# Flamingo layer: gated cross-attention, then a gated top-two mixture of experts

A Trainium2 kernel in raw Bass, and a series of changes to it. Each change is traced through the code, then its result is given.

The kernel uses raw engine queues ordered by named semaphores. A software pipeline over the `B` sequences runs on every queue: each `step(t, ...)` holds one stage per sequence, at offsets from `N_AT` to `D_AT`, and a sequence's last stage is GpSimd scattering two normalized rows per token into `xs_dram` through rings of `NX` slots. `tiles` then walks `NT` expert tiles of 128 rows: SP loads `xt`, TensorE and ScalarE run the two-layer expert, VectorE adds the bias into `y_s`, and GpSimd scatters `y_s` to `y_dram` at the rows in `dest`. At the end SP loads both choices into `yc` in `NC` chunks of `CH` sequences. In each chunk VectorE adds the gated rows to the first half of `x_all`, TensorE and ScalarE do the second half with the diagonal matrices `diag`, and SP stores the chunk.

## The inputs

The reference program's inputs, by name, type and shape:

~~~text
x: float32 [32, 128, 128]
ctx_1024: float32 [32, 128, 128]
g_xattn: float32 [1]
g_ffn: float32 [1]
L0_xattn_w_out: float32 [128, 128]
L0_xattn_b_out: float32 [128]
L0_ffn_Wg: float32 [128, 8]
L0_ffn_W1: float32 [8, 128, 512]
L0_ffn_b1: float32 [8, 512]
L0_ffn_W2: float32 [8, 512, 128]
L0_ffn_b2: float32 [8, 128]
~~~

## The kernel

This version passes the check below. Parts that the changes do not touch are left out, as marked.

~~~python
from contextlib import ExitStack
import concourse.bass as bass
from concourse import mybir
F32 = mybir.dt.float32
BF16 = mybir.dt.bfloat16
I32 = mybir.dt.int32
U32 = mybir.dt.uint32
ALU = mybir.AluOpType
ACT = mybir.ActivationFunctionType
AX = mybir.AxisListType
P = 128
HD = 8
LN_EPS = 1e-5
GATE_EPS = 1e-9
def flamingo_layer(nc, x, ctx, g_xattn, g_ffn, w_out, b_out, Wg, W1, b1, W2, b2, out):
    B, S, D = x.shape
    E = Wg.shape[1]
    FF = W1.shape[2]
    T = B * S
    K = 2
    CAP = 2 * K * T // E
    H = D // HD
    G = 4
    J = H // G
    KQ = 4
    NX = 8
    SCALE = 1.0 / float(D) ** 0.5
    NF = FF // P
    MID = T
    REGION = 2 * T + P
    PAD_ROW = E * REGION
    NT = K * T // P + E - 1
    NI, NV = NT // 4, NT % 4
    assert NV == 3 and NT * P > K * T + (E - 1) * (P - 1) and S == P and D == P
    ROW = D + 1
    NZ = K * T // (4 * P)
    assert NZ == 3 * 5 + 1
    CH = 4
    CHUNKS = (0, 2, 8, 14, 20, 26, B)
    NC = B // CH
    xs_dram = nc.dram_tensor("expert_rows", [PAD_ROW + P, ROW], F32, kind="Internal").ap()
    y_dram = nc.dram_tensor("choice_rows", [K * T, D], F32, kind="Internal").ap()
    with ExitStack() as es:
        def sb(name, shape, dt=F32):
            return es.enter_context(nc.sbuf_tensor(name, shape, dt))
        def sem(name):
            return es.enter_context(nc.semaphore(name))
        S_ALL = es.enter_context(nc.psum_tensor("max_scores", [P, 1024], F32))
        E_ALL = es.enter_context(nc.psum_tensor("main_scores", [P, 2048], F32))
        M0 = es.enter_context(nc.psum_tensor("mixed0", [P, 512], F32))
        M1 = es.enter_context(nc.psum_tensor("mixed1", [P, 512], F32))
        S_BANK = [S_ALL[:, 512 * i:512 * i + 512] for i in range(2)]
        E_BANK = [E_ALL[:, 512 * i:512 * i + 512] for i in range(4)]
# ... lines 54 to 78 left out
        ED = FF + D + NF
# ... lines 80 to 142 left out
        tile_r3 = sb("tile_r3", [1, NT])
        tile_r4 = sb("tile_r4", [1, NT])
        expert_tab = sb("expert_tab", [1, NT], I32)
        row_tab = sb("row_tab", [1, NT], I32)
        pad_tab = sb("pad_tab", [1, E], I32)
        xt = sb("xt", [P, 4, ROW])
        dest = sb("dest", [P, 4, 1], U32)
        xtT = sb("xtT", [P, 2, P])
        ex_cur = sb("ex_cur", [P, 4, ED])
        hT = sb("hT", [P, 2, NF, P])
        y_s = sb("y_s", [P, 4, D])
        yc = sb("yc", [P, K, B, D])
        diag = sb("diag", [P, K, B // 2, P])
        kT_high = kT[:, :, :].rearrange("p u k -> p (u k)").bitcast(BF16).rearrange("p (u k two) -> p u k two", u=KQ, two=2)[:, :, :, 1]
        qT_high = qT[:, :, :, :].rearrange("p u j q -> p (u j q)").bitcast(BF16).rearrange("p (u j q two) -> p u j q two", u=KQ, j=J, two=2)[:, :, :, :, 1]
        QK_T = M0[:, 0:2 * P]
        PLACE, CARRY = M0[:, 0:2 * E], M0[:, 2 * E:4 * E]
        O_T = M0[:, 2 * P:4 * P].rearrange("p (x k) -> p x k", k=16)
        O_ALL = M1[:, 0:2 * P]
        A_T, X_T, MAX_T = M1[:, 0:P], M1[:, P:2 * P], M1[:, 256:256 + P // 2].bitcast(BF16)
        PROJ, LOGIT = M0[:, 64:64 + D], M0[:, 192:192 + E]
        X_BANK, H_BANK, Y_BANK = S_BANK, E_BANK[0:2], E_BANK[2:4]
        iota_done, const_done, chain = sem("iota_done"), sem("const_done"), sem("chain")
        pool_const = sem("pool_const")
        gate_loaded, w_loaded, moe_loaded = sem("gate_loaded"), sem("w_loaded"), sem("moe_loaded")
# ... lines 168 to 187 left out
        gexp_ready, gexp_done = sem("gexp_ready"), sem("gexp_done")
        pad_tab_done = sem("pad_tab_done")
        table_done, pads_out = sem("table_done"), sem("pads_out")
        xt_loaded = [sem(f"xt_loaded{v}") for v in range(4)]
        xt_psum, xtT_ready, ex_ready, dest_ready = sem("xt_psum"), sem("xtT_ready"), sem("ex_ready"), sem("dest_ready")
        h_psum, hT_ready, y_psum = sem("h_psum"), sem("hT_ready"), sem("y_psum")
        y_ready = [sem(f"y_ready{v}") for v in range(4)]
        y_out = [sem(f"y_out{v}") for v in range(4)]
        yc_loaded = [sem(f"yc_loaded{k}") for k in range(NC)]
        gates_done = sem("gates_done")
        first_added, fin_done = sem("first_added"), sem("fin_done")
        act_fin_done = sem("act_fin_done")
        diag_done, sum_psum = sem("diag_done"), sem("sum_psum")
        stored = sem("stored")
        def at(s, scale=1, plus=0):
            return s * scale + plus
        def wait(eng, semaphore, value):
            if isinstance(value, int) and value < 1:
                return
            eng.wait_ge(semaphore, value)
        def wait_alone(eng, semaphore, value):
            eng.wait_ge(const_done, 1)
            eng.wait_ge(semaphore, value)
        def cols(s, width=P):
            return slice(s * width, s * width + width)
        def chunk_due(s):
            return CHUNKS.index(s) if s in CHUNKS[:-1] else None
        N_AT, X_AT, A_AT, M_AT, B_AT, P_AT, Q_AT, C_AT, W_AT, R_AT, K_AT, D_AT = 2, 1, 0, -1, -3, -4, -5, -6, -7, -8, -9, -10
        def pipeline(step):
            for t in range(-N_AT, B - D_AT):
                step(t, *[t + k if 0 <= t + k < B else None for k in (N_AT, X_AT, A_AT, M_AT, B_AT, P_AT, Q_AT, C_AT, W_AT, R_AT, K_AT, D_AT)])
        PREP_AT = 0
        def gone(t, stage):
            return max(0, min(B, t + stage))
        def write_pads(eng, experts):
            eng.wait_ge(pad_tab_done, 1)
            ends = [eng.value_load(pad_tab[0:1, e:e + 1], min_val=0, max_val=PAD_ROW) for e in experts]
            for u in range(NX):
                eng.wait_ge(row_out[u], 32 * (B // NX))
            for r in ends:
                eng.dma_start(xs_dram[bass.ds(r, P), :], pad[:, :]).then_inc(pads_out, 16)
        def tiles(eng, early, front, back):
            def turn(i, v, end=4 + 2):
                for part, k in ((early, 2), (front, 1), (back, 0)):
                    if v + k < end:
                        part(i + (v + k) // 4, (v + k) % 4)
            early(0, 0)
            early(0, 1)
            front(0, 0)
            for v in range(4):
                turn(0, v)
            with eng.Fori(1, NI) as i:
                for v in range(4):
                    turn(i, v)
            for v in range(NV):
                turn(NI, v, NV)
        block = es.enter_context(nc.Block())
        @block.sync
        def _(sp):
# ... lines 247 to 250 left out
            def load_sequences(k):
                part = slice(CHUNKS[k], CHUNKS[k + 1])
                sp.dma_start(xa[:, part, :], xv[:, part, :]).then_inc(x_loaded[k], 16)
                sp.dma_start(ca[:, part, :], cv[:, part, :]).then_inc(ctx_loaded[k], 16)
# ... lines 255 to 268 left out
            def side_transfer(k):
                pair = slice(k // 2 * 2, k // 2 * 2 + 2)
                if k < E and k % 2 == 0:
                    sp.dma_start(ex_sb[:, pair, 0:FF], w1v[:, pair, :]).then_inc(moe_loaded, 16)
                elif k < E:
                    sp.dma_start(w2s[:, pair], w2v[:, pair]).then_inc(moe_loaded, 16)
                elif k == E:
                    sp.dma_start(ex_sb[:, :, FF:FF + D], b2.partition_broadcast(P)).then_inc(moe_loaded, 16)
                elif k <= E + NZ:
                    sp.dma_start(zrows[k - E - 1], zeros[:, :]).then_inc(zeroed, 16)
            sp.wait_ge(pool_const, 1)
            def step(t, n, x, a, m, b, p, q, c, w, r, k, d):
                if a is not None and a >= 2:
                    sp.wait_ge(qkT_ready, a)
                    side_transfer(a - 2)
            pipeline(step)
            sp.dma_start(xs_dram[PAD_ROW:PAD_ROW + P, :], pad[:, :]).then_inc(pads_out, 16)
            write_pads(sp, range(0, E, 2))
            sp.wait_ge(table_done, 1)
            first_rows = [sp.value_load(row_tab[0:1, v:v + 1], min_val=0, max_val=PAD_ROW) for v in range(4)]
            sp.wait_ge(pads_out, 16 * (E + 1))
            for v in range(4):
                sp.dma_start(xt[:, v, :], xs_dram[bass.ds(first_rows[v], P), :]).then_inc(xt_loaded[v], 16)
            def load_tile(i, v):
                t = i * 4 + v
                wait(sp, xt_psum, t - 3)
                wait(sp, dest_ready, t - 3)
                r = sp.value_load(row_tab[0:1, bass.ds(t, 1)], min_val=0, max_val=PAD_ROW)
                sp.dma_start(xt[:, v, :], xs_dram[bass.ds(r, P), :]).then_inc(xt_loaded[v], 16)
            with sp.Fori(1, NI) as i:
                for v in range(4):
# ... lines 300 to 302 left out
            for v in range(4):
                sp.wait_ge(y_out[v], 16 * (NI + (v < NV)))
            yv = y_dram[0:K * T, :].rearrange("(c p b) d -> c p b d", c=K, p=P)
            for k in range(NC):
                for c in range(K):
                    sp.dma_start(yc[:, c, CH * k:CH * k + CH, :], yv[c, :, CH * k:CH * k + CH, :]).then_inc(yc_loaded[k], 16)
            ov = out.rearrange("b s d -> s b d")
            for k in range(NC):
                sp.wait_ge(fin_done, CH // 2 * (k + 1))
                sp.wait_ge(act_fin_done, k + 1)
                sp.dma_start(ov[:, CH * k:CH * k + CH, :], xa[:, CH * k:CH * k + CH, :]).then_inc(stored, 16)
            sp.wait_ge(stored, 16 * NC)
        @block.gpsimd
        def _(pool):
# ... lines 317 to 319 left out
            nc.gpsimd.iota(lane_i[:, :], [[-1, J]], base=P, channel_multiplier=1)
            nc.gpsimd.memset(neg_half[:, :], -0.5).then_inc(iota_done, 1)
            nc.gpsimd.memset(negmax[:, :, :, :], 0.0).then_inc(negmax_clear, 1)
            def constants():
                for j in range(2):
                    nc.gpsimd.memset(values[:, :, :, j, :, 16 * (1 - j):16 * (2 - j)], 0.0)
                    nc.gpsimd.memset(values[:, :, :, j, :, 16 * j + HD:16 * j + 16], 1.0)
                nc.gpsimd.iota(ids[:, :, :], [[1, B], [T, 2]], base=0, channel_multiplier=B)
                nc.gpsimd.iota(pair_i[:, :, :], [[-1, E], [1, E]], base=0, channel_multiplier=0)
                nc.gpsimd.iota(tile_i[:, :], [[1, NT]], base=0, channel_multiplier=0, allow_small_or_imprecise_dtypes=True)
                nc.gpsimd.iota(pad[:, D:D + 1].bitcast(I32), [[0, 1]], base=K * T, channel_multiplier=1)
                nc.gpsimd.memset(pad[:, 0:D], 0.0)
                nc.gpsimd.memset(every[:, 0, :], 1.0)
                nc.gpsimd.memset(every[:, 1, :], -1.0)
                for t in (carry[:, 1, :], carry0[:, :]):
                    nc.gpsimd.iota(t.rearrange("p (k e) -> p k e", k=2), [[-1, 2], [REGION, E]], base=MID, channel_multiplier=0,
                                   allow_small_or_imprecise_dtypes=True)
                nc.gpsimd.memset(zeros[:, :], 0.0).then_inc(pool_const, 1)
            def step(t, n, x, a, m, b, p, q, c, w, r, k, d):
                if d is not None:
                    pool.wait_ge(slot_done, at(d, 1, 1))
                    pool.wait_ge(ids_done, at(d, 1, 1))
                    pool.wait_ge(xn2_ready, at(d, 1, 1))
                    for i in range(2):
                        nc.gpsimd.indirect_dma_start(
                            xs_dram, bass.IndirectOffsetOnAxis(ap=slot_i[:, d % NX, i:i + 1], axis=0),
                            xrow[:, d % NX, i, :], None).then_inc(row_out[d % NX], 16)
                if b is not None:
                    if b == 0:
                        pool.wait_ge(prep_done, 3)
                    pool.wait_ge(xn_ready, at(b, 1, 1))
                    nc.gpsimd.tensor_tensor(x_all[:, cols(b)], x_all[:, cols(b)], bias_out[:, :], ALU.add).then_inc(xb_done, 1)
                if b is not None:
                    if b == 0:
                        pool.wait_ge(pool_const, 1)
                    if chunk_due(b) is not None:
                        pool.wait_ge(ctx_loaded[chunk_due(b)], 16)
                    wait(pool, o_ready, at(b, 1, -1))
                    by_strip = ctx_all[:, cols(b)].rearrange("p (g s j d) -> p s g j d", g=G, s=2, j=2)
                    for j in range(2):
                        last = nc.gpsimd.tensor_copy(values[:, b % 2, :, j, :, 16 * j:16 * j + HD], by_strip[:, :, :, j, :])
                    last.then_inc(values_ready, 1)
                if n is not None:
                    pool.wait_ge(ln1_var, at(n, 1, 1))
                    nc.gpsimd.tensor_tensor(rstd1[:, n % 2:n % 2 + 1], ve1[:, n % 2:n % 2 + 1], neg_half[:, :],
                                            ALU.pow).then_inc(ln1_rstd, 1)
                if c is not None:
                    wait(pool, row_out[c % NX], c // NX * 32)
                    nc.gpsimd.tensor_copy(xrow[:, c % NX, :, D:D + 1].bitcast(I32),
                                          ids[:, c:c + 1, :].rearrange("p b k -> p (b k)").unsqueeze(2)).then_inc(ids_done, 1)
                    pool.wait_ge(ln2_var, at(c, 1, 1))
                    nc.gpsimd.tensor_tensor(rstd2[:, c % 2:c % 2 + 1], ve2[:, c % 2:c % 2 + 1], neg_half[:, :],
                                            ALU.pow).then_inc(ln2_rstd, 1)
                if t == PREP_AT:
                    constants()
            pipeline(step)
            pool.wait_ge(gates_done, 1)
            for k in range(NC):
                for c in range(K):
                    for u in range(CH // 2):
                        q = CH * k + CH // 2 + u
                        last = nc.gpsimd.tensor_scalar(diag[:, c, CH // 2 * k + u, :], ident[:, :], gw[:, c, q:q + 1], None, ALU.mult)
            last.then_inc(diag_done, 1)
            pool.wait_ge(zeroed, 16 * NZ)
            last_row = pool.snap(K * T - 1)
            def scatter_tile(i, v):
                wait_alone(pool, y_ready[v], i)
                nc.gpsimd.indirect_dma_start(y_dram, bass.IndirectOffsetOnAxis(ap=dest[:, v, :], axis=0), y_s[:, v, :],
                                             None, bounds_check=last_row, oob_is_err=False).then_inc(y_out[v], 16)
            with pool.Fori(1, NI + 1) as i:
                for v in range(4):
                    scatter_tile(i, v)
            for v in range(NV):
                scatter_tile(NI + 1, v)
        @block.scalar
        def _(act):
            act.wait_ge(gate_loaded, 32)
            nc.scalar.activation(tanh_g[:, :], gates[:, :], ACT.Tanh).then_inc(tanh_done, 1)
            def step(t, n, x, a, m, b, p, q, c, w, r, k, d):
                if b is not None:
                    act.wait_ge(m_psum, at(b, 1, 1))
                    wait(act, attnT_psum, gone(t + 1, C_AT))
                    wait(act, xn2T_psum, gone(t + 1, R_AT))
                    wait(act, e_ready, at(b, G, -G))
                    nc.scalar.copy(mT[:, b % 2, :], MAX_T).then_inc(mT_ready, 1)
                if c is not None:
                    act.wait_ge(attnT_psum, at(c, 1, 1))
                    wait(act, xn2T_psum, gone(t + 1, R_AT))
                    wait(act, proj_ready, at(c, 1, -1))
                    nc.scalar.copy(aT[:, c % 2, :], A_T).then_inc(aT_ready, 1)
                if r is not None:
                    act.wait_ge(xn2T_psum, at(r, 1, 1))
                    wait(act, logit_ready, at(r, 1, -1))
                    nc.scalar.copy(xn2T[:, r % 2, :], X_T).then_inc(xn2T_ready, 1)
                if a is not None:
                    if a == 0:
                        act.wait_ge(const_done, 1)
                    act.wait_ge(qkT_psum, at(a, 1, 1))
                    wait(act, e_ready, at(a, G, (1 - KQ) * G))
                    nc.scalar.copy(kT[:, a % KQ, :], QK_T[:, P:2 * P])
                    for j in range(J):
                        last = nc.scalar.activation(qT[:, a % KQ, j, :], QK_T[:, 0:P], ACT.Copy, scale=head_mask[:, j:j + 1])
                    last.then_inc(qkT_ready, 1)
                if b is not None:
                    for g in range(2):
                        act.wait_ge(e_ready, at(b, G, 2 * g + 2))
                        if g == 0:
                            wait(act, o_ready, at(b, 1, -1))
                        nc.scalar.activation(probs[:, b % 2, 2 * g:2 * g + 2, :].rearrange("p g k -> p (g k)"),
                                             E_ALL[:, 1024 * g:1024 * g + 1024], ACT.Exp, scale=SCALE).then_inc(exp_done, 2)
                if p is not None:
                    act.wait_ge(o_ready, at(p, 1, 1))
                    wait(act, oT_psum, at(p, 1, -1))
                    nc.scalar.copy(oS[:, p % 2, :], O_ALL).then_inc(oS_ready, 1)
            pipeline(step)
            write_pads(act, range(1, E, 2))
            act.wait_ge(gexp_ready, 1)
            nc.scalar.activation(texp[:, :, :], tdiff[:, :, :], ACT.Exp).then_inc(gexp_done, 1)
            def gelu(i, v):
                t = i * 4 + v
                act.wait_ge(h_psum, t + 1)
                wait(act, y_psum, t - 1)
                for c in range(NF):
                    last = nc.scalar.activation(hT[:, v % 2, c, :], H_BANK[v % 2][:, c * P:c * P + P], ACT.Gelu,
                                                bias=ex_cur[:, v, FF + D + c:FF + D + c + 1])
                last.then_inc(hT_ready, 1)
            for v in range(4):
                gelu(0, v)
# ... lines 448 to 452 left out
            for k in range(NC):
                s = CH * k + CH // 2
                act.wait_ge(sum_psum, k + 1)
                nc.scalar.copy(x_all[:, s * D:(s + CH // 2) * D], E_BANK[k % 4][:, 0:CH // 2 * D]).then_inc(act_fin_done, 1)
        @block.tensor
        def _(pe):
            pe.wait_ge(const_done, 1)
            def prepare():
                pe.wait_ge(w_loaded, 64)
                pe.wait_ge(wout_ordered, 1)
                nc.tensor.transpose(E_BANK[0][:, 0:P], wout_p[:, :], ident[:, :]).then_inc(woutT_psum, 1)
                nc.tensor.transpose(E_BANK[1][:, 0:E * NF], b1_rows[:, :], ident[0:E * NF, 0:E * NF]).then_inc(b1T_psum, 1)
            def step(t, n, x, a, m, b, p, q, c, w, r, k, d):
                if t == PREP_AT + 1:
# ... lines 467 to 469 left out
                def max_scores(s, h):
                    if s is None:
                        return
                    pe.wait_ge(qkT_ready, at(s, 1, 1))
                    wait(pe, max_done, at(s, 2, h))
                    for j in range(J):
                        for g in (2 * h, 2 * h + 1):
                            strip = slice(32 * g, 32 * g + 32)
                            last = nc.tensor.matmul(S_BANK[g % 2][:, j * P:j * P + P], qT_high[strip, s % KQ, j, :],
                                                    kT_high[strip, s % KQ, :], start=True, stop=True)
                    last.then_inc(s_ready, 1)
# ... lines 481 to 491 left out
                wait(pe, x1_done, gone(t, C_AT))
                wait(pe, lg_done, gone(t, R_AT))
                wait(pe, carry_done, gone(t, K_AT))
                if a is not None:
                    if chunk_due(a) is not None:
# ... lines 497 to 499 left out
                    nc.tensor.transpose(QK_T[:, 0:P], xn[:, a % 2, :], ident[:, :])
                    nc.tensor.transpose(QK_T[:, P:2 * P], ctx_all[:, cols(a)], ident[:, :]).then_inc(qkT_psum, 1)
                if b is not None:
                    wait(pe, exp_done, at(b, G))
# ... lines 504 to 508 left out
                    for j in range(J):
                        for g in range(G):
# ... lines 511 to 513 left out
                            if j == J - 1:
                                last.then_inc(e_ready, 1)
                max_scores(m, 1)
                wait(pe, qkT_ready, gone(t + 1, A_AT))
                if c is not None:
                    pe.wait_ge(aT_ready, at(c, 1, 1))
                    nc.tensor.matmul(PROJ, aT[:, c % 2, :], woutT[:, :], start=True, stop=True).then_inc(proj_ready, 1)
                if r is not None:
                    pe.wait_ge(xn2T_ready, at(r, 1, 1))
                    nc.tensor.matmul(LOGIT, xn2T[:, r % 2, :], wg_sb[:, :], start=True, stop=True).then_inc(logit_ready, 1)
                if q is not None:
                    pe.wait_ge(oS_ready, at(q, 1, 1))
                    for h2 in range(2):
                        last = nc.tensor.transpose(M0[:, (2 + h2) * P:(3 + h2) * P], oS[:, q % 2, h2 * P:h2 * P + P], ident[:, :])
                    last.then_inc(oT_psum, 1)
                if k is not None:
                    pe.wait_ge(chosen_done, at(k, 1, 1))
                    for i in range(2):
                        nc.tensor.matmul(PLACE[:, i * E:i * E + E], before[:, i, :], chosen[:, k % 2, i, :], start=True, stop=True)
                        last = nc.tensor.matmul(CARRY[:, i * E:i * E + E], every[:, i, :], chosen[:, k % 2, i, :], start=True, stop=True)
                    last.then_inc(cum_ready, 1)
                if p is not None:
                    pe.wait_ge(exp_done, at(p, G, G))
                    pe.wait_ge(values_ready, at(p, 1, 1))
                    wait(pe, mT_ready, gone(t + 1, B_AT))
                    wait(pe, aT_ready, gone(t + 1, C_AT))
                    wait(pe, xn2T_ready, gone(t + 1, R_AT))
                    for h2 in range(2):
                        for j in range(2):
                            head = (2 * h2 + j) * P
                            for g in range(G):
                                last = nc.tensor.matmul(O_ALL[32 * g:32 * g + 32, h2 * P:h2 * P + P], values[:, p % 2, h2, j, g, :],
                                                        probs[:, p % 2, g, head:head + P],
                                                        start=(j == 0), stop=(j == 1), skip_group_check=True)
                    last.then_inc(o_ready, 1)
                max_scores(a, 0)
            pipeline(step)
            pe.wait_ge(table_done, 1)
            pe.wait_ge(moe_loaded, 16 * 9)
            def early(i, v):
                t = i * 4 + v
                pe.wait_ge(xt_loaded[v], i * 16 + 16)
                wait(pe, xtT_ready, t - 1)
                nc.tensor.transpose(X_BANK[v % 2][:, 0:P], xt[:, v, 0:D], ident[:, :]).then_inc(xt_psum, 1)
            def front(i, v):
                t = i * 4 + v
                pe.wait_ge(xtT_ready, t + 1)
                pe.wait_ge(ex_ready, t + 1)
                wait(pe, hT_ready, t - 1)
                for c in range(NF):
                    last = nc.tensor.matmul(H_BANK[v % 2][:, c * P:c * P + P], ex_cur[:, v, c * P:c * P + P],
                                            xtT[:, v % 2, :], start=True, stop=True)
                last.then_inc(h_psum, 1)
            def back(i, v):
                t = i * 4 + v
                e = pe.value_load(expert_tab[0:1, bass.ds(t, 1)], min_val=0, max_val=E - 1)
                pe.wait_ge(hT_ready, t + 1)
                if v >= 2:
                    pe.wait_ge(y_ready[v - 2], i + 1)
                else:
                    wait(pe, y_ready[v + 2], i)
                for c in range(NF):
                    last = nc.tensor.matmul(Y_BANK[v % 2][:, 0:D], hT[:, v % 2, c, :],
                                            w2_sb[:, bass.ds(e * (NF * D) + c * D, D)], start=(c == 0), stop=(c == NF - 1))
                last.then_inc(y_psum, 1)
            tiles(pe, early, front, back)
            pe.wait_ge(diag_done, 1)
            for v in (2, 3):
                pe.wait_ge(y_ready[v], NI + (v < NV))
            for k in range(NC):
                s = CH * k + CH // 2
                wait(pe, act_fin_done, k - 3)
                nc.tensor.matmul(E_BANK[k % 4][:, 0:CH // 2 * D], ident[:, :], x_all[:, s * D:(s + CH // 2) * D],
                                 start=True, stop=False, skip_group_check=True)
                pe.wait_ge(yc_loaded[k], 16 * K)
                for u in range(CH // 2):
                    for c in range(K):
                        last = nc.tensor.matmul(E_BANK[k % 4][:, u * D:u * D + D], diag[:, c, CH // 2 * k + u, :], yc[:, c, s + u, :],
                                                start=False, stop=(c == K - 1), skip_group_check=True)
                last.then_inc(sum_psum, 1)
        @block.vector
        def _(dve):
            links = [0]
            def link(ins):
                links[0] += 1
                ins.then_inc(chain, 1)
                dve.wait_ge(chain, links[0])
            dve.wait_ge(iota_done, 1)
            V = nc.vector
            V.tensor_scalar(ident[:, :], diff_i[:, :], 0.0, None, ALU.is_equal)
# ... lines 604 to 610 left out
            V.tensor_tensor(head_mask[:, :], row_head[:, :], col_i[:, 0:J], ALU.is_equal)
            V.tensor_scalar(pick[:, :, :], lane_low[:, :].unsqueeze(2).to_broadcast([P, J, P]), 0.0, None, ALU.is_equal).then_inc(const_done, 1)
            dve.wait_ge(const_done, 1)
            dve.wait_ge(negmax_clear, 1)
            def order_weights():
                dve.wait_ge(w_loaded, 64)
                V.tensor_copy(wout_p[:, :].rearrange("p (s g k) -> p s g k", s=2, g=G),
                              wout_sb[:, :].rearrange("p (g s k) -> p s g k", s=2, g=G)).then_inc(wout_ordered, 1)
            def scale_weights():
                dve.wait_ge(pool_const, 1)
                V.tensor_scalar(earlier[:, :, :], pair_i[:, :, :], 0.0, None, ALU.is_lt)
                dve.wait_ge(tanh_done, 1)
                dve.wait_ge(woutT_psum, 1)
                V.tensor_scalar(woutT[:, :], E_BANK[0][:, 0:P], tanh_g[:, 0:1], None, ALU.mult).then_inc(prep_done, 1)
                V.tensor_scalar(bias_out[:, :], bias_out[:, :], tanh_g[:, 0:1], None, ALU.mult).then_inc(prep_done, 1)
                dve.wait_ge(b1T_psum, 1)
                V.tensor_copy(ex_sb[:, :, FF + D:ED], E_BANK[1][:, 0:E * NF].rearrange("p (e c) -> p e c", e=E)).then_inc(prep_done, 1)
            def ln_aggr(mv, st, ve, u, aggr_sem, count, var_sem):
                V.bn_aggr(mv[:, u, :], st[:, u, :]).then_inc(aggr_sem, 1)
                dve.wait_ge(aggr_sem, count)
                V.tensor_scalar(ve[:, u:u + 1], mv[:, u, 1:2], LN_EPS, None, ALU.add).then_inc(var_sem, 1)
            def step(t, n, x, a, m, b, p, q, c, w, r, k, d):
# ... lines 633 to 636 left out
                def maximum(h):
                    if m is None:
                        return
                    dve.wait_ge(s_ready, at(m, 2, h + 1))
                    if h == 0:
                        wait(dve, m_psum, at(m, 1, -2))
                    V.tensor_reduce(negmax[:, m % 3, 2 * h:2 * h + 2, 0:J], S_ALL[:, :].rearrange("p (g j k) -> p g j k", g=2, j=J),
                                    AX.X, ALU.max, negate=True).then_inc(max_done, 1)
# ... lines 645 to 648 left out
                if k is not None:
                    dve.wait_ge(top_idx, at(k, 1, 1))
                    V.tensor_tensor(chosen[:, k % 2, :, :], iota8[:, :].unsqueeze(1).to_broadcast([P, 2, E]),
                                    topi[:, k % 2, 0:2].unsqueeze(2).to_broadcast([P, 2, E]), ALU.is_equal).then_inc(chosen_done, 1)
                if x is not None:
                    dve.wait_ge(ln1_rstd, at(x, 1, 1))
                    wait(dve, qkT_psum, at(x, 1, -1))
                    V.tensor_scalar(xn[:, x % 2, :], x_all[:, cols(x)], mv1[:, x % 2, 0:1],
                                    rstd1[:, x % 2:x % 2 + 1], ALU.subtract, ALU.mult).then_inc(xn_ready, 1)
                if n is not None:
                    if chunk_due(n) is not None:
                        dve.wait_ge(x_loaded[chunk_due(n)], 16)
                    V.bn_stats(st1[:, n % 2, :], x_all[:, cols(n)]).then_inc(ln1_stats, 1)
                if w is not None:
                    wait(dve, row_out[w % NX], w // NX * 32)
                    dve.wait_ge(ln2_rstd, at(w, 1, 1))
                    V.tensor_scalar(xrow[:, w % NX, :, 0:D], x_all[:, cols(w)].unsqueeze(1).to_broadcast([P, 2, D]),
                                    mv2[:, w % 2, 0:1], rstd2[:, w % 2:w % 2 + 1], ALU.subtract, ALU.mult).then_inc(xn2_ready, 1)
                if n is not None:
                    wait_alone(dve, ln1_stats, at(n, 1, 1))
                    ln_aggr(mv1, st1, ve1, n % 2, ln1_aggr, at(n, 1, 1), ln1_var)
                maximum(1)
                wait(dve, proj_ready, gone(t + 1, C_AT))
                wait(dve, logit_ready, gone(t + 1, R_AT))
                wait(dve, oT_psum, gone(t + 1, Q_AT))
                wait(dve, cum_ready, gone(t + 1, K_AT))
                if q is not None:
                    V.reciprocal(rsum[:, q % 2, :], O_T[:, :, HD]).then_inc(rsum_done, 1)
# ... lines 677 to 679 left out
                if q is not None:
                    dve.wait_ge(rsum_done, at(q, 1, 1))
                    wait(dve, attnT_psum, at(q, 1, -1))
                    V.tensor_tensor(attn[:, q % 2, :].rearrange("p (x k) -> p x k", k=HD), O_T[:, :, 0:HD],
                                    rsum[:, q % 2, :].unsqueeze(2).to_broadcast([P, H, HD]), ALU.mult).then_inc(attn_ready, 1)
                if r is not None:
                    V.tensor_copy(lg[:, r % 2, :], LOGIT).then_inc(lg_done, 1)
# ... lines 687 to 699 left out
                if k is not None:
                    dve.wait_ge(place_done, at(k, 1, 1))
                    V.tensor_tensor(place2[:, :, :], place[:, :, :], chosen[:, k % 2, :, :], ALU.mult).then_inc(picked, 1)
                    dve.wait_ge(picked, at(k, 1, 1))
                    wait(dve, row_out[k % NX], k // NX * 32)
                    with nc.allow_low_precision("one number that isn't zero, a whole one"):
                        V.tensor_reduce(slot_i[:, k % NX, :], place2[:, :, :], AX.X, ALU.add).then_inc(slot_done, 1)
            pipeline(step)
            V.tensor_tensor(tdiff[:, :, :], top_all[:, :, :], top_all[:, :, 0:1].to_broadcast([P, B, 8]), ALU.subtract).then_inc(gexp_ready, 1)
            dve.wait_ge(carry_done, B)
            last_carry = carry[0:1, (B - 1) % 2, :]
# ... lines 711 to 732 left out
            link(V.tensor_reduce(tile_r[:, :], past_step[:, :, 0:E - 1], AX.X, ALU.add))
            link(V.scalar_tensor_tensor(out=tile_r2[:, :], in0=tile_i[:, :], scalar=float(P), in1=tile_r[:, :], op0=ALU.mult, op1=ALU.add))
            link(V.tensor_scalar(tile_r3[:, :], tile_r2[:, :], r_off[:, 0:1], float(-PAD_ROW), ALU.add, ALU.add))
            link(V.tensor_scalar(tile_r[:, :], past[:, :, E - 1], -1.0, 1.0, ALU.mult, ALU.add))
            link(V.tensor_tensor(tile_r4[:, :], tile_r3[:, :], tile_r[:, :], ALU.mult))
            V.tensor_scalar(row_tab[:, :], tile_r4[:, :], float(PAD_ROW), None, ALU.add).then_inc(table_done, 1)
            dve.wait_ge(gexp_done, 1)
            link(V.tensor_reduce(gsum[:, :], texp[:, :, :], AX.X, ALU.add))
            link(V.tensor_scalar(gden[:, :], gsum[:, :], GATE_EPS, 1.0, ALU.mult, ALU.add))
            link(V.tensor_tensor(gden2[:, :], gden[:, :], texp[:, :, 1], ALU.add))
            link(V.reciprocal(grec[:, :], gden2[:, :]))
            link(V.tensor_scalar(gw[:, 0, :], grec[:, :], tanh_g[:, 1:2], None, ALU.mult))
            V.tensor_tensor(gw[:, 1, :], gw[:, 0, :], texp[:, :, 1], ALU.mult).then_inc(gates_done, 1)
            dve.wait_ge(moe_loaded, 16 * 9)
            def early(i, v):
                t = i * 4 + v
                e = dve.value_load(expert_tab[0:1, bass.ds(t, 1)], min_val=0, max_val=E - 1)
                wait(dve, y_ready[v], i)
                wait(dve, hT_ready, t - 3)
                V.tensor_copy(ex_cur[:, v, :], ex_sb[:, bass.ds(e, 1), :].rearrange("p e f -> p (e f)")).then_inc(ex_ready, 1)
                dve.wait_ge(xt_psum, t + 1)
                V.tensor_copy(xtT[:, v % 2, :], X_BANK[v % 2][:, 0:P]).then_inc(xtT_ready, 1)
                wait(dve, xt_loaded[v], i * 16 + 16)
                wait(dve, y_out[v], i * 16)
                V.tensor_copy(dest[:, v, :], xt[:, v, D:D + 1].bitcast(U32)).then_inc(dest_ready, 1)
            def back(i, v):
                t = i * 4 + v
                dve.wait_ge(y_psum, t + 1)
                V.tensor_tensor(y_s[:, v, :], Y_BANK[v % 2][:, 0:D], ex_cur[:, v, FF:FF + D], ALU.add).then_inc(y_ready[v], 1)
            tiles(dve, early, lambda i, v: None, back)
            dve.wait_ge(gates_done, 1)
            for k in range(NC):
                dve.wait_ge(yc_loaded[k], 16 * K)
                mine = range(CH * k, CH * k + CH // 2)
                for s in mine:
                    V.scalar_tensor_tensor(out=x_all[:, cols(s)], in0=yc[:, 0, s, :], scalar=gw[:, 0, s:s + 1], in1=x_all[:, cols(s)],
                                           op0=ALU.mult, op1=ALU.add).then_inc(first_added, 1)
                for u, s in enumerate(mine):
                    dve.wait_ge(first_added, CH // 2 * k + u + 1)
                    V.scalar_tensor_tensor(out=x_all[:, cols(s)], in0=yc[:, 1, s, :], scalar=gw[:, 1, s:s + 1], in1=x_all[:, cols(s)],
                                           op0=ALU.mult, op1=ALU.add).then_inc(fin_done, 1)
_INS = ['x', 'ctx_1024', 'g_xattn', 'g_ffn', 'L0_xattn_w_out', 'L0_xattn_b_out', 'L0_ffn_Wg', 'L0_ffn_W1', 'L0_ffn_b1',
        'L0_ffn_W2', 'L0_ffn_b2']
def kernel(**inputs):
    import numpy as _np
    import concourse.bacc as _bacc
    from concourse import mybir as _mybir
    from concourse.bass_utils import run_bass_kernel_spmd as _run
    nc = _bacc.Bacc("TRN2", target_bir_lowering=False, num_devices=1)
    arrays, args = {}, []
    for name in _INS:
        a = _np.ascontiguousarray(inputs[name])
        arrays[f"in_{name}_dram"] = a
        args.append(nc.dram_tensor(f"in_{name}_dram", a.shape, _mybir.dt.from_np(a.dtype), kind="ExternalInput").ap())
    shape = inputs["x"].shape
    args.append(nc.dram_tensor("out_0_dram", shape, _mybir.dt.float32, kind="ExternalOutput").ap())
# ... lines 789 to 792 left out
~~~

## The check

Each version is built for the chip and then run in the instruction-level simulator with its race detector on. The run must end, and the outputs must be finite and agree with the reference within bounds. A version can fail by a data race (a PSUM bank conflict among them), a semaphore race, a deadlock, NaN or inf, wrong values, a read of memory that it has not written, or a refusal by the build. The simulator fills memory that was never written with NaN and refuses most reads of bytes that still belong to an earlier tile.

## Change 1, to the kernel above

~~~diff
--- before.py
+++ after.py
@@ -152,7 +152,8 @@
         hT = sb("hT", [P, 2, NF, P])
         y_s = sb("y_s", [P, 4, D])
         yc = sb("yc", [P, K, B, D])
-        diag = sb("diag", [P, K, B // 2, P])
+        diag = sb("diag", [P, 2 * NI, P])
+        gate_col = sb("gate_col", [P, 2 * NI])
         kT_high = kT[:, :, :].rearrange("p u k -> p (u k)").bitcast(BF16).rearrange("p (u k two) -> p u k two", u=KQ, two=2)[:, :, :, 1]
         qT_high = qT[:, :, :, :].rearrange("p u j q -> p (u j q)").bitcast(BF16).rearrange("p (u j q two) -> p u j q two", u=KQ, j=J, two=2)[:, :, :, :, 1]
         QK_T = M0[:, 0:2 * P]
@@ -197,7 +198,7 @@
         gates_done = sem("gates_done")
         first_added, fin_done = sem("first_added"), sem("fin_done")
         act_fin_done = sem("act_fin_done")
-        diag_done, sum_psum = sem("diag_done"), sem("sum_psum")
+        diag_done, sum_psum, gw_done = sem("diag_done"), sem("sum_psum"), sem("gw_done")
         stored = sem("stored")
         def at(s, scale=1, plus=0):
             return s * scale + plus
@@ -334,7 +335,12 @@
                 for t in (carry[:, 1, :], carry0[:, :]):
                     nc.gpsimd.iota(t.rearrange("p (k e) -> p k e", k=2), [[-1, 2], [REGION, E]], base=MID, channel_multiplier=0,
                                    allow_small_or_imprecise_dtypes=True)
+                nc.gpsimd.memset(gate_col[:, K * B // 2:], 0.0)
                 nc.gpsimd.memset(zeros[:, :], 0.0).then_inc(pool_const, 1)
+            def scatter_rows(d, i):
+                nc.gpsimd.indirect_dma_start(
+                    xs_dram, bass.IndirectOffsetOnAxis(ap=slot_i[:, d % NX, i:i + 1], axis=0),
+                    xrow[:, d % NX, i, :], None).then_inc(row_out[d % NX], 16)
             def step(t, n, x, a, m, b, p, q, c, w, r, k, d):
                 if d is not None:
                     pool.wait_ge(slot_done, at(d, 1, 1))
@@ -374,12 +380,6 @@
                     constants()
             pipeline(step)
             pool.wait_ge(gates_done, 1)
-            for k in range(NC):
-                for c in range(K):
-                    for u in range(CH // 2):
-                        q = CH * k + CH // 2 + u
-                        last = nc.gpsimd.tensor_scalar(diag[:, c, CH // 2 * k + u, :], ident[:, :], gw[:, c, q:q + 1], None, ALU.mult)
-            last.then_inc(diag_done, 1)
             pool.wait_ge(zeroed, 16 * NZ)
             last_row = pool.snap(K * T - 1)
             def scatter_tile(i, v):
@@ -389,6 +389,10 @@
             with pool.Fori(1, NI + 1) as i:
                 for v in range(4):
                     scatter_tile(i, v)
+                    if v % 2 == 0:
+                        j = i * 2 + (v // 2 - 2)
+                        nc.gpsimd.tensor_tensor(diag[:, bass.ds(j, 1), :].rearrange("p j q -> p (j q)"), ident[:, :],
+                                                gate_col[:, bass.ds(j, 1)].to_broadcast([P, P]), ALU.mult).then_inc(diag_done, 1)
             for v in range(NV):
                 scatter_tile(NI + 1, v)
         @block.scalar
@@ -577,7 +581,7 @@
                                             w2_sb[:, bass.ds(e * (NF * D) + c * D, D)], start=(c == 0), stop=(c == NF - 1))
                 last.then_inc(y_psum, 1)
             tiles(pe, early, front, back)
-            pe.wait_ge(diag_done, 1)
+            pe.wait_ge(diag_done, K * B // 2)
             for v in (2, 3):
                 pe.wait_ge(y_ready[v], NI + (v < NV))
             for k in range(NC):
@@ -588,7 +592,7 @@
                 pe.wait_ge(yc_loaded[k], 16 * K)
                 for u in range(CH // 2):
                     for c in range(K):
-                        last = nc.tensor.matmul(E_BANK[k % 4][:, u * D:u * D + D], diag[:, c, CH // 2 * k + u, :], yc[:, c, s + u, :],
+                        last = nc.tensor.matmul(E_BANK[k % 4][:, u * D:u * D + D], diag[:, c * (B // 2) + CH // 2 * k + u, :], yc[:, c, s + u, :],
                                                 start=False, stop=(c == K - 1), skip_group_check=True)
                 last.then_inc(sum_psum, 1)
         @block.vector
@@ -742,7 +746,10 @@
             link(V.tensor_tensor(gden2[:, :], gden[:, :], texp[:, :, 1], ALU.add))
             link(V.reciprocal(grec[:, :], gden2[:, :]))
             link(V.tensor_scalar(gw[:, 0, :], grec[:, :], tanh_g[:, 1:2], None, ALU.mult))
-            V.tensor_tensor(gw[:, 1, :], gw[:, 0, :], texp[:, :, 1], ALU.mult).then_inc(gates_done, 1)
+            V.tensor_tensor(gw[:, 1, :], gw[:, 0, :], texp[:, :, 1], ALU.mult).then_inc(gw_done, 1)
+            dve.wait_ge(gw_done, 1)
+            V.tensor_copy(gate_col[:, 0:K * B // 2].rearrange("p (c k u) -> p c k u", c=K, u=CH // 2),
+                          gw[:, :, :].rearrange("p c (k u) -> p c k u", u=CH)[:, :, :, CH // 2:CH]).then_inc(gates_done, 1)
             dve.wait_ge(moe_loaded, 16 * 9)
             def early(i, v):
                 t = i * 4 + v
~~~

The gate diagonals move from one block before the `y_s` scatters into GpSimd's scatter loop, two per iteration, read from a new `gate_col` that VectorE fills from `gw`. Two things are to be checked: whether `diag_done` at `K * B // 2` means that every `diag` entry the final matmuls index holds its own gate, and whether every `gate_col` column the loop reads is written beforehand.

`NZ == 3 * 5 + 1` makes `B` 32, and nine `moe_loaded` transfers make `E` 8, so `NT` is 71 and `NI` 17. With `i` from 1 to 17, `j = i * 2 + (v // 2 - 2)` runs 0 to 33 in order, one `diag_done` increment each. By the Trainium skill's "GPSIMD Engine Reference" every core works in order and an instruction completes when all eight are done, so a count of 32 means entries 0 to 31 are written. The matmuls index 16c + 2k + u, 0 to 31. The `gate_col` copy puts `gw` of choice c, sequence 4k + 2 + u in that column, the sequence `yc[:, c, s + u, :]` names. The 32nd product waits for `y_ready[2]` at 16, which `tiles` posts.

VectorE's copy writes columns 0 to 31 after `dve.wait_ge(gw_done, 1)` and posts `gates_done`, for which GpSimd waits before the loop. Columns 32 and 33 are memset in `constants`, ahead of the memset that posts `pool_const`. GpSimd waits for `pool_const` at `b == 0`, step 3, and `constants` runs in step 0. All 34 columns are written and ordered.

Verdict: it passes the check.

Result: the version passed the check.

## Change 2, on top of change 1

~~~diff
--- before.py
+++ after.py
@@ -346,10 +346,8 @@
                     pool.wait_ge(slot_done, at(d, 1, 1))
                     pool.wait_ge(ids_done, at(d, 1, 1))
                     pool.wait_ge(xn2_ready, at(d, 1, 1))
-                    for i in range(2):
-                        nc.gpsimd.indirect_dma_start(
-                            xs_dram, bass.IndirectOffsetOnAxis(ap=slot_i[:, d % NX, i:i + 1], axis=0),
-                            xrow[:, d % NX, i, :], None).then_inc(row_out[d % NX], 16)
+                    wait(pool, qkT_psum, gone(t + 1, A_AT))
+                    scatter_rows(d, 0)
                 if b is not None:
                     if b == 0:
                         pool.wait_ge(prep_done, 3)
@@ -365,6 +363,9 @@
                     for j in range(2):
                         last = nc.gpsimd.tensor_copy(values[:, b % 2, :, j, :, 16 * j:16 * j + HD], by_strip[:, :, :, j, :])
                     last.then_inc(values_ready, 1)
+                if d is not None:
+                    wait(pool, cum_ready, gone(t + 1, K_AT))
+                    scatter_rows(d, 1)
                 if n is not None:
                     pool.wait_ge(ln1_var, at(n, 1, 1))
                     nc.gpsimd.tensor_tensor(rstd1[:, n % 2:n % 2 + 1], ve1[:, n % 2:n % 2 + 1], neg_half[:, :],
@@ -757,11 +758,11 @@
                 wait(dve, y_ready[v], i)
                 wait(dve, hT_ready, t - 3)
                 V.tensor_copy(ex_cur[:, v, :], ex_sb[:, bass.ds(e, 1), :].rearrange("p e f -> p (e f)")).then_inc(ex_ready, 1)
-                dve.wait_ge(xt_psum, t + 1)
-                V.tensor_copy(xtT[:, v % 2, :], X_BANK[v % 2][:, 0:P]).then_inc(xtT_ready, 1)
                 wait(dve, xt_loaded[v], i * 16 + 16)
                 wait(dve, y_out[v], i * 16)
                 V.tensor_copy(dest[:, v, :], xt[:, v, D:D + 1].bitcast(U32)).then_inc(dest_ready, 1)
+                dve.wait_ge(xt_psum, t + 1)
+                V.tensor_copy(xtT[:, v % 2, :], X_BANK[v % 2][:, 0:P]).then_inc(xtT_ready, 1)
             def back(i, v):
                 t = i * 4 + v
                 dve.wait_ge(y_psum, t + 1)
~~~

GpSimd's two row scatters per sequence are split around the `values` copies, each behind a new wait, and VectorE's `early` copies `dest` before `xtT`. Two things are to be checked: whether the waits on `qkT_psum` and `cum_ready` are met without work that GpSimd issues after them, and whether the `y_out[v]` wait, now ahead of the `xtT` copy, needs nothing that this copy releases.

In step t, 10 to 41, GpSimd waits for `qkT_psum` at min(32, t + 1) and `cum_ready` at min(32, t - 8). TensorE posts these in its own step t, for a = t and k = t - 9; with 32 sequences both reach 32. The `xn` it transposes came from `ln1_rstd`, GpSimd's step t - 2. In step t VectorE waits for `ln1_rstd` of t + 1 and `ln2_rstd` of t - 7, and TensorE for `values_ready` of t - 4: all from GpSimd's step t - 1. The `row_out` waits concern rows scattered in step t - 4 or before. In the printed lines, what GpSimd posts after the new waits serves step t + 1 onward, so both are met.

For tile t = 4i + v, `y_out[v]` at 16i needs the scatter of tile t - 4, gated by `y_ready[v]` at i. VectorE posts that in `back` of tile t - 4, which precedes this `early` in its queue, because `early` runs two tiles ahead of `back`. TensorE's `back` of t - 4 follows its `front` of t - 3, so it needs `xtT` only through tile t - 3. The wait needs nothing from the copy behind it.

Verdict: it passes the check.

Result: the version passed the check.

## Change 3, on top of change 2

~~~diff
--- before.py
+++ after.py
@@ -335,7 +335,6 @@
                 for t in (carry[:, 1, :], carry0[:, :]):
                     nc.gpsimd.iota(t.rearrange("p (k e) -> p k e", k=2), [[-1, 2], [REGION, E]], base=MID, channel_multiplier=0,
                                    allow_small_or_imprecise_dtypes=True)
-                nc.gpsimd.memset(gate_col[:, K * B // 2:], 0.0)
                 nc.gpsimd.memset(zeros[:, :], 0.0).then_inc(pool_const, 1)
             def scatter_rows(d, i):
                 nc.gpsimd.indirect_dma_start(
@@ -380,6 +379,7 @@
                 if t == PREP_AT:
                     constants()
             pipeline(step)
+            nc.gpsimd.memset(gate_col[:, K * B // 2:], 0.0)
             pool.wait_ge(gates_done, 1)
             pool.wait_ge(zeroed, 16 * NZ)
             last_row = pool.snap(K * T - 1)
@@ -758,11 +758,11 @@
                 wait(dve, y_ready[v], i)
                 wait(dve, hT_ready, t - 3)
                 V.tensor_copy(ex_cur[:, v, :], ex_sb[:, bass.ds(e, 1), :].rearrange("p e f -> p (e f)")).then_inc(ex_ready, 1)
+                dve.wait_ge(xt_psum, t + 1)
+                V.tensor_copy(xtT[:, v % 2, :], X_BANK[v % 2][:, 0:P]).then_inc(xtT_ready, 1)
                 wait(dve, xt_loaded[v], i * 16 + 16)
                 wait(dve, y_out[v], i * 16)
                 V.tensor_copy(dest[:, v, :], xt[:, v, D:D + 1].bitcast(U32)).then_inc(dest_ready, 1)
-                dve.wait_ge(xt_psum, t + 1)
-                V.tensor_copy(xtT[:, v % 2, :], X_BANK[v % 2][:, 0:P]).then_inc(xtT_ready, 1)
             def back(i, v):
                 t = i * 4 + v
                 dve.wait_ge(y_psum, t + 1)
~~~

The memset of `gate_col`'s tail columns moves from `constants` to just after GpSimd's pipeline, and VectorE's `early` copies `xtT` before `dest` again. Two things are to be checked: whether the memset's write is ordered by a completed wait before the loop's `tensor_tensor` reads those columns, and whether `dest_ready` still follows the read of `xt` that `load_tile` must not overwrite.

`gate_col` has 2 * 17 = 34 columns, and the moved memset writes 32 and 33 after `pipeline(step)`, with no `then_inc`. The loop's product for j = 32, at `i` = 17 and `v` = 0, reads column 32. The waits between are on `gates_done`, `const_done` and `y_ready[v]`, posted by VectorE, and `zeroed`, posted by SP's DMAs. GpSimd's last compute increment before the memset is `ln2_rstd` for c = 31, in step 37; `pool_const` is far earlier. Nothing the product waited for tells that the memset completed, and a place ahead in the queue does not show completion, so the read of `gate_col` races with the write.

A chip would not be harmed: by the Trainium skill's "GPSIMD Engine Reference" each core serves the same 16 partitions of every instruction in turn, and `diag` entries 32 and 33 lie past the matmuls' highest index, 31.

The `dest` copy reads `xt[:, v, D:D + 1]` and itself posts `dest_ready`. `load_tile` for tile t + 4 waits for `xt_psum` and `dest_ready` at t + 1, so both reads of the slot are over. That place holds.

Verdict: it fails with a data race.

Result: the version failed with a data race.

~~~text
RaceCondition: Single-core race (core 0)
READ(gate_col) without proper synchronization with prior op WRITE(gate_col) which is Pool instruction #282, but this READ is only synchronized with Pool instructions through #273.
Prior Instruction I-1168 :  PL Memset out=[dt.float32@gate_col_set+32:[[34, 128], [1, 2]]] mode=Const constant=0 
Current Instruction I-1181 :  PL TensorTensor out=[dt.float32@diag_set:R[Pool_tmp_1194][[4352, 128], [1, 128]]] in=[dt.float32@ident_set:[[128, 128], [1, 128]], dt.float32@gate_col_set:R[Pool_tmp_1188][[34, 128], [0, 128]]] op=AluOpType.mult  update:S[diag_done]++1
~~~

## Change 4, on top of change 2

~~~diff
--- before.py
+++ after.py
@@ -335,7 +335,6 @@
                 for t in (carry[:, 1, :], carry0[:, :]):
                     nc.gpsimd.iota(t.rearrange("p (k e) -> p k e", k=2), [[-1, 2], [REGION, E]], base=MID, channel_multiplier=0,
                                    allow_small_or_imprecise_dtypes=True)
-                nc.gpsimd.memset(gate_col[:, K * B // 2:], 0.0)
                 nc.gpsimd.memset(zeros[:, :], 0.0).then_inc(pool_const, 1)
             def scatter_rows(d, i):
                 nc.gpsimd.indirect_dma_start(
@@ -758,11 +757,11 @@
                 wait(dve, y_ready[v], i)
                 wait(dve, hT_ready, t - 3)
                 V.tensor_copy(ex_cur[:, v, :], ex_sb[:, bass.ds(e, 1), :].rearrange("p e f -> p (e f)")).then_inc(ex_ready, 1)
+                dve.wait_ge(xt_psum, t + 1)
+                V.tensor_copy(xtT[:, v % 2, :], X_BANK[v % 2][:, 0:P]).then_inc(xtT_ready, 1)
                 wait(dve, xt_loaded[v], i * 16 + 16)
                 wait(dve, y_out[v], i * 16)
                 V.tensor_copy(dest[:, v, :], xt[:, v, D:D + 1].bitcast(U32)).then_inc(dest_ready, 1)
-                dve.wait_ge(xt_psum, t + 1)
-                V.tensor_copy(xtT[:, v % 2, :], X_BANK[v % 2][:, 0:P]).then_inc(xtT_ready, 1)
             def back(i, v):
                 t = i * 4 + v
                 dve.wait_ge(y_psum, t + 1)
~~~

The memset of `gate_col`'s columns from `K * B // 2` on is removed, and VectorE's `early` copies `xtT` before `dest` again. Two things are to be checked: whether every `gate_col` column that the scatter loop's `tensor_tensor` reads, up to `2 * NI - 1`, is still written by some instruction, and whether the waits on `xt_psum` and `y_out[v]` can be met in the restored order.

`gate_col` is declared with `2 * NI` columns; `NI` is 17 (`NT` = 64 + 8 - 1 = 71), so 34. VectorE's `tensor_copy` writes `gate_col[:, 0:K * B // 2]`, which is 0 to 31 with `B` = 32. The removed memset wrote 32 and 33; every line naming the buffer is printed, and none is left that writes them. The loop's `j = i * 2 + (v // 2 - 2)` still ends at 33. At `i` = 17, `v` = 0, after `scatter_tile` passes `y_ready[0]` at 17, `gate_col[:, bass.ds(j, 1)]` is column 32, a read of memory the kernel has not written.

A chip would not be harmed: the garbage product lands in `diag` entry 32 and the next in 33, while the matmuls index only 0 to 31.

In `early`, `xt_psum` at t + 1 needs the loaded tile and the `xtT` copy of tile t - 2. `y_out[v]` at 16i needs the scatter of tile t - 4, whose `y_ready[v]` VectorE posted in an earlier `back`. Both waits are met, so the run gets as far as column 32 and ends there.

Verdict: it reads memory that it has not written, or goes out of bounds.

Result: the version read memory that it had not written, or went out of bounds.

~~~text
RuntimeError: Attempt to read data for sbuf tensor gate_col (id: 107) accessed memory that's uninitialized
~~~

## Change 5, to the kernel above

~~~diff
--- before.py
+++ after.py
@@ -763,12 +763,12 @@
             dve.wait_ge(gates_done, 1)
             for k in range(NC):
                 dve.wait_ge(yc_loaded[k], 16 * K)
-                mine = range(CH * k, CH * k + CH // 2)
+                mine = range(CH * k, CH * k + CH - 1)
                 for s in mine:
                     V.scalar_tensor_tensor(out=x_all[:, cols(s)], in0=yc[:, 0, s, :], scalar=gw[:, 0, s:s + 1], in1=x_all[:, cols(s)],
                                            op0=ALU.mult, op1=ALU.add).then_inc(first_added, 1)
                 for u, s in enumerate(mine):
-                    dve.wait_ge(first_added, CH // 2 * k + u + 1)
+                    dve.wait_ge(first_added, (CH - 1) * k + u + 1)
                     V.scalar_tensor_tensor(out=x_all[:, cols(s)], in0=yc[:, 1, s, :], scalar=gw[:, 1, s:s + 1], in1=x_all[:, cols(s)],
                                            op0=ALU.mult, op1=ALU.add).then_inc(fin_done, 1)
 _INS = ['x', 'ctx_1024', 'g_xattn', 'g_ffn', 'L0_xattn_w_out', 'L0_xattn_b_out', 'L0_ffn_Wg', 'L0_ffn_W1', 'L0_ffn_b1',
~~~

VectorE's final gated additions cover `CH - 1` sequences of each chunk instead of `CH // 2`, and its `first_added` wait is rescaled to match. Two things are to be checked: whether each sequence of `x_all` is finished by one engine alone, with TensorE's read and ScalarE's write of it ordered against VectorE, and whether `fin_done` at `CH // 2 * (k + 1)` covers all of VectorE's writes to chunk `k`.

With `CH` = 4, VectorE's `mine` is now sequences 4k to 4k + 2. TensorE takes `s = CH * k + CH // 2` and reads two sequences, 4k + 2 and 4k + 3; ScalarE copies the sums back over both. Sequence 4k + 2 has two owners. For k = 0, the `ident` matmul reads sequence 2 of `x_all` after waits on `diag_done`, `y_ready[2]` and `y_ready[3]`, ahead of its wait for `yc_loaded[0]`. VectorE's third first-pass add writes `cols(2)` after `gates_done` and `yc_loaded[0]`, a DMA count. The latest TensorE increment it has waited for is the last `y_psum`, posted before that matmul. Write and read of `x_all` are unordered: a data race. On a chip the gated rows could be added twice, once by each owner.

`fin_done` now gets three increments a chunk, while SP still waits for 2(k + 1). At k = 2 the count 6 is there with nothing of chunk 2 added. This second fault comes later: `fin_done` is posted only in the second pass, behind the first-pass write to sequence 2.

Verdict: it fails with a data race.

Result: the version failed with a data race.

~~~text
RaceCondition: Single-core race (core 0)
WRITE(x_all) without proper synchronization with prior op READ(x_all) which is PE instruction #2722, but this WRITE is only synchronized with PE instructions through #2721.
Prior Instruction I-5718 :  PE Matmult wait:S[y_ready3]>=17 out=[dt.float32@main_scores_set:[[2048, 128], [1, 256]]] in=[dt.float32@x_all_set+256:[[4096, 128], [1, 256]], dt.float32@ident_set:[[128, 128], [1, 128]]] start_tensor_calc=True stop_tensor_calc=False tile_size=(128, 128) tile_position=(0, 0) 
[cut]
~~~
